# A change to a kernel

A Trainium2 kernel in raw Bass. Each change is traced through the code before it is run; then its result is given, and at the end why.

## The inputs

From the reference program:

~~~python
kernel_name = 'mk_decoder_preln_d2_seqx_r4_ca5b38'
~~~

The reference program's inputs, by name, type and shape:

~~~text
x: float32 [8, 112, 512]
ctx_2048: float32 [8, 375, 512]
mask_Bx1xSxS_fk0: float32 [8, 1, 112, 112]
mask_BxS2_bk0: bool [8, 375]
L0_attn_Wq: float32 [512, 32, 64]
L0_attn_bq: float32 [32, 64]
L0_attn_Wk: float32 [512, 8, 64]
L0_attn_bk: float32 [8, 64]
L0_attn_Wv: float32 [512, 8, 64]
L0_attn_bv: float32 [8, 64]
L0_attn_Wo: float32 [32, 64, 512]
L0_attn_bo: float32 [512]
L0_attn_sinks: float32 [32]
L0_xattn_Wq: float32 [512, 512]
L0_xattn_Wk: float32 [512, 512]
L0_xattn_Wv: float32 [512, 512]
L0_xattn_Wo: float32 [512, 512]
L0_xattn_gate: float32 [1, 32, 1, 1]
L0_ffn_router_logits: float32 [512, 8]
L0_ffn_gating_einsum: float32 [8, 2, 512, 512]
L0_ffn_linear: float32 [8, 512, 512]
L0_ffn_per_expert_scale: float32 [8]
L0_ffn_router_scale: float32 [512]
L1_attn_Wq: float32 [2048, 512]
L1_attn_Wk_down: float32 [64, 512]
L1_attn_Wk_up: float32 [512, 64]
L1_attn_Wv_down: float32 [96, 512]
L1_attn_Wv_up: float32 [512, 96]
L1_attn_k_anchor: float32 [512]
L1_attn_v_anchor: float32 [512]
L1_attn_Wo: float32 [512, 2048]
L1_ffn_amp_w: float32 [512, 512]
L1_ffn_amp_b: float32 [512]
L1_ffn_ph_w: float32 [512, 512]
L1_ffn_ph_b: float32 [512]
L1_ffn_ent_w: float32 [2, 512, 2048]
L1_ffn_ent_b: float32 [2, 2048]
L1_ffn_ent_pw: float32 [2, 2048, 512]
L1_ffn_ent_pb: float32 [2, 512]
L1_ffn_path_w: float32 [2, 2, 512, 512]
L1_ffn_path_b: float32 [2, 2, 512]
L1_ffn_phase: float32 [2, 2, 512]
L1_ffn_ln3_g: float32 [2, 512]
L1_ffn_ln3_b: float32 [2, 512]
L1_ffn_ln4_g: float32 [2, 512]
L1_ffn_ln4_b: float32 [2, 512]
~~~

## The kernel

This version passes the check below. Parts that the changes do not touch are left out, as marked.

~~~python
from contextlib import ExitStack
import numpy as np
import concourse.bass as bass
from concourse import mybir
F32 = mybir.dt.float32
U8 = mybir.dt.uint8
U32 = mybir.dt.uint32
ALU = mybir.AluOpType
ACT = mybir.ActivationFunctionType
AX = mybir.AxisListType
NBATCH = 8
S = 112
D = 512
SC = 375
KC = 125
UB = 2
NU = NBATCH // UB
UT = UB * S
FMIN = float(np.finfo(np.float32).min)
NT = NBATCH * S // 128
SLOTS = 128
FIRST, MORE = 8, 13
NBLK = FIRST + MORE
class Sems:
# ... lines 25 to 28 left out
    def of(self, name):
# ... lines 30 to 32 left out
    def up(self, name, key, by=1):
        self.n[name] = self.n.get(name, 0) + by
        assert (name, key) not in self.value, (name, key)
        self.value[name, key] = self.n[name]
        return self.of(name), by
    def landed(self, name, key):
        return self.up(name, key, 16)
    def at(self, name, key):
        return (self.of(name), 0) if self.counting else (self.of(name), self.counted[name, key])
# ... lines 42 to 46 left out
    def wait_ge(self, sem, value):
        if value > self.seen.get(sem.name, 0):
            self.seen[sem.name] = value
            self.e.wait_ge(sem, value)
class Counted:
    def then_inc(self, *a):
        return self
    def wait_ge(self, *a, **k):
        return self
    indirect_dma_start = matmul = transpose = activation = tensor_tensor = tensor_scalar = scalar_tensor_tensor = wait_ge
    tensor_reduce = tensor_copy = bn_stats = bn_aggr = reciprocal = memset = dma_start = wait_ge
def spread(main, fill, cost):
    out, spent, k = [], 0.0, 0
    every = sum(cost(s) for s in main) / max(1e-9, sum(cost(s) for s in fill)) if fill else 0.0
    due = 0.0
    for s in main:
        out.append(s)
        spent += cost(s)
        while k < len(fill) and due + cost(fill[k]) * every / 2 <= spent:
            out.append(fill[k])
            due += cost(fill[k]) * every
            k += 1
    return out + fill[k:]
CST = {}
def constants():
    parts = []
    def add(name, a):
        at = sum(p.shape[1] for p in parts)
# ... lines 75 to 106 left out
    spread = np.zeros((128, 512), f)
# ... lines 108 to 126 left out
NROW = 1608
ROW2 = ["ampb", "phb", "ph00", "ph01", "ph10", "ph11", "entpb0", "entpb1", "pb00", "pb01", "pb10", "pb11",
        "g30", "b30", "g31", "b31", "g40", "b40", "g41", "b41"]
WSLOTS = 10
# ... lines 131 to 135 left out
def cost(step):
    return COST.get(step[0], 0.0)
def rows(st, bs):
# ... lines 139 to 150 left out
def attend0(n):
    at = [(m // 4, m % 4) if 0 <= m < 4 * NU else None for m in (n, n - 1, n - 2)]
    here, behind, last = at
# ... lines 154 to 180 left out
def context(b):
    return [("ck", b, c) for c in range(4)] + [("cv", b, t) for t in range(3)]
# ... lines 183 to 189 left out
def attendx():
    gaps = []
    for n in range(len(TASKS) + 3):
        turns, tail, mine = [], [], shifts(n)
# ... lines 194 to 196 left out
        head = []
# ... lines 198 to 210 left out
    for b in range(NBATCH):
        for k, step in ((2, ("xd", b)), (3, ("xr", b)), (4, ("xb", b)), (5, ("xw", b))):
            head, tail = gaps[min(12 * (b + 1) + k, len(gaps) - 1)]
            if step[0] in ("xd", "xr") or 12 * (b + 1) + k >= len(gaps):
                tail.append(step)
            else:
                head.append(step)
# ... lines 218 to 227 stand in the diff
                nxt = norms(1, (b + 4, b + 5)) + nxt + turns(1, (b + 4, b + 5))
            fill, nxt = fill + nxt[:len(nxt) // 2], nxt[len(nxt) // 2:]
        elif b // UB + 1 < NU:
            fill = fill + nxt
# ... lines 232 to 236 left out
        for n in mine:
# ... lines 238 to 241 left out
            head, tail = gaps[n]
            due -= sum(cost(s) for s in head + tail)
            some = []
            while fill and (due > cost(fill[0]) / 2 or n == mine[-1]):
# ... lines 246 to 258 stand in the diff
        if j + 1 < NBLK:
            out += [("bt", j + 1), ("load", "rows", j + 3)]
# ... lines 261 to 270 stand in the diff
        ("kq1", u, c) for c in range(8)]
def attend1(n):
    at = [(m // 4, m % 4) if 0 <= m < 4 * NU else None for m in (n, n - 1, n - 2)]
    here, behind, last = at
# ... lines 275 to 294 left out
def readout():
    out, waves = [], (2, 3, 6, 7)
    for b in range(NBATCH + 3):
        if b + 1 < NBATCH:
            out += [("turn", 4, b + 1)]
        if b < NBATCH:
            out += [("r5", b)]
            if b + 2 < NBATCH:
                out += [("load", "c5t", b + 2)]
            if b + 2 < NBATCH:
                out += norms(4, (b + 2,))
        if b - 1 in waves:
            out += [("mode", waves.index(b - 1))]
        if b in waves:
            out += [("angle", waves.index(b))]
        if 1 <= b <= NBATCH:
            out += [("t5", b - 1), ("v5", b - 1)]
            if b + 1 < NBATCH:
                out += [("load", "c5", b + 1)]
        if b in waves:
            out += [("sine", waves.index(b))]
        if b >= 3:
            out += [("turn", 5, b - 3)] if b - 3 < NBATCH - 1 else []
# ... lines 318 to 334 stand in the diff
    out += [("load", "w0q", n) for n in range(4)] + [("load", "w0o", 0), ("load", "x", 2), ("load", "x", 3), ("load", "fill", 0)]
    out += rows(0, (0, 1)) + rows(0, (2, 3)) + project0(0)
    for u in range(NU - 1):
# ... lines 338 to 354 left out
    for u in range(NU):
        nxt = project1(u + 1) if u + 1 < NU else []
        if u + 2 < NU:
# ... lines 358 to 374 stand in the diff
        out.append(("bound", t) if t < 4 else ("wave", t - 4))
    out += [("wave", 3)] + [("bound", t) for t in range(4, NT)] + [("bcomb", 0), ("bcomb", 1), ("paths", 0)]
    steps = [(l, part, t) for l in range(2) for part in range(2) for t in range(NT)]
    last = len(steps) - 1
# ... lines 379 to 395 left out
ANY = (4, 5, 6, 7)
LOW = (4, 5, 6)
ALL = tuple(range(8))
# ... lines 399 to 405 stand in the diff
        return ALL if k == "kq0" and a[0] == 0 else ANY, 1, [("rope_in", (k, *a))]
    if k in ("vp0", "vp1"):
        return ALL if k == "vp0" and a[0] == 0 else ANY, 1, [("vproj", (k, *a))]
# ... lines 409 to 436 left out
    if k == "xr":
        return LOW, 1, [("rT", a)]
    if k == "xb":
        return LOW, 2, [("onorm", (*a, n)) for n in range(2)]
# ... lines 441 to 453 stand in the diff
        return (5, 6, 7), 1, [("r5m", a)]
    if k == "t5":
        return (5, 6, 7), 1, [("p5", a)]
# ... lines 457 to 463 stand in the diff
        z = 2 * (a[0] % 2)
        return (z, z + 1), 2, [("amp_in", a), ("ph_in", a)]
# ... lines 466 to 468 left out
        return (a[0] % 4,), 1, [("y", a[:1])]
    return (), 0, []
# ... lines 471 to 483 stand in the diff
        got = list(may) if len(may) == count else sorted(may, key=lambda m: (taken[m], m))[:count]
        bank[step] = got
        past[step] = [] if group else [frees[m] for m in got if frees[m]]
        for m, ev in zip(got, events):
            taken[m], frees[m] = n, ev
    return bank, past
# ... lines 490 to 496 stand in the diff
            return ctx.enter_context(nc.sbuf_tensor(name, shape, dt))
        sems = Sems(lambda name: ctx.enter_context(nc.semaphore(name)))
        up, at, landed = sems.up, sems.at, sems.landed
        order = build_order()
        bank_of, past_of = place(order)
        PS = ctx.enter_context(nc.psum_tensor("PS", [128, 8, 512], F32))
        x = sb("x", [128, NBATCH, D])
        xT = sb("xT", [128, 4, NBATCH * S])
        W = sb("W", [128, WSLOTS, 2048])
        R = sb("R", [128, RSIZE])
        cst = sb("cst", [128, NCST])
        col = sb("col", [128, NCOL])
        row = sb("row", [128, NROW])
# ... lines 510 to 526 left out
        def C(name, lo=0, hi=128):
            at_, n = CST[name]
            return cst[lo:hi, at_:at_ + n]
        def CL(name):
            at_, n = COLS[name]
            return col[:, at_:at_ + n]
# ... lines 533 to 536 left out
        place_ = [0]
        def carve(n):
            o = place_[0]
            place_[0] += n
            assert place_[0] <= RSIZE, place_[0]
            return R[:, o:o + n]
# ... lines 543 to 563 left out
        place_[0] = 0
# ... lines 565 to 575 left out
        place_[0] = half0
# ... lines 577 to 593 left out
        place_[0] = 0
        XN2 = carve(NBATCH * D).rearrange("p (b n) -> p b n", b=NBATCH)
        carve(2080)
        XB = carve(3 * D).rearrange("p (z n) -> p z n", z=3)
        BT = carve(2 * 4 * SLOTS).rearrange("p (z k n) -> p z k n", z=2, k=4)
# ... lines 599 to 607 stand in the diff
        xs_rows = nc.dram_tensor("xs_rows", (NBLK * SLOTS, D), F32, kind="Internal").ap()
        ys_rows = nc.dram_tensor("ys_rows", (NBLK * SLOTS, D), F32, kind="Internal").ap()
        place_[0] = 0
# ... lines 611 to 623 left out
        place_[0] = 0
        C5 = carve(2 * 1500).rearrange("p (z k n) -> p z k n", z=2, k=4)
        M5 = carve(2 * 1536).rearrange("p (z t n) -> p z t n", z=2, t=3)
        MF = carve(3000).rearrange("p (b n) -> p b n", b=8)
        NB = carve(2 * SC).rearrange("p (z n) -> p z n", z=2)
# ... lines 629 to 639 stand in the diff
        H = carve(NT * D).rearrange("p (t n) -> p t n", t=NT)
        TS = carve(4 * D).rearrange("p (k n) -> p k n", k=4)
        assert place_[0] <= keep
        W0 = W[:, 0, :].rearrange("p (k n) -> p k n", k=4)
        Wamp = [W0, W[:, 4, :].rearrange("p (k n) -> p k n", k=4)]
        def rb(name):
# ... lines 646 to 652 stand in the diff
        def tcol(t):
            return slice(t * 128, t * 128 + 128)
# ... lines 655 to 666 left out
        for n, step in enumerate([s for s in order if s[0] == "scale" and s[1] != 2]):
# ... lines 668 to 703 left out
        def out_of(step, which):
            return at(("even_out", "odd_out")[which % 2], step)
        def tensor(e, w):
# ... lines 707 to 710 left out
            def turn(st_, b):
# ... lines 712 to 794 left out
            def vx(b):
# ... lines 796 to 809 left out
            def cv(b, t):
# ... lines 811 to 851 left out
            def xv(b, c, par):
# ... lines 853 to 861 left out
            def xcv(b, c, par, t_):
# ... lines 863 to 876 left out
            def xb(b):
# ... lines 878 to 884 left out
            def xw(b):
# ... lines 886 to 891 left out
            def route():
# ... lines 893 to 899 left out
            def rank():
# ... lines 901 to 910 left out
            def bt(j):
# ... lines 912 to 952 left out
            def kq1(u, c):
# ... lines 954 to 960 left out
                o.then_inc(*up("proj", ("kq1", u, c)))
            def s1(u, n):
                m = bank(("s1", u, n))
                i, g, z = n // 2, n % 2, u % 2
                for j in range(4):
                    w.wait_ge(*at("rope", ("ku", u, g)))
                    w.wait_ge(*at("rope", ("kq1", u, 4 * g + j)))
# ... lines 968 to 973 left out
            def p1(u, n, r):
# ... lines 975 to 979 left out
                t.then_inc(*up("p_turned", ("p1", u, n, r)))
            def v1(u, n, r):
                m = bank(("v1", u, n, r))
                i, g, z = n // 2, n % 2, u % 2
                w.wait_ge(*out_of(("p1", u, n, r), r))
                w.wait_ge(*at("vproj", ("vp1", u, i)))
                kv = 2 * g + r
                e.matmul(PS[:, m, 0:448], LV[0:S, z, i, kv * 128:(kv + 1) * 128], LP[0:S, lp_slot["p1", u, n, r], :], start=True,
# ... lines 988 to 994 stand in the diff
                    o = e.matmul(PS[0:S, m, :], LOT[:, n % 2, c, :], Wlo[2 * g + c // 4][:, c % 4, :], start=c == 0, stop=c == 7)
                o.then_inc(*up("attended", ("w1", u, n)))
            def r5(b):
# ... lines 998 to 1002 left out
                o.then_inc(*up("scores", ("r5", b)))
            def t5(b):
# ... lines 1005 to 1008 left out
                t.then_inc(*up("p_turned", ("t5", b)))
            def v5(b):
# ... lines 1011 to 1014 left out
                o.then_inc(*up("values", ("v5", b)))
# ... lines 1016 to 1031 stand in the diff
                w.wait_ge(*at("d_ampph", 0))
                for b, *_ in parts_of(t):
# ... lines 1034 to 1037 left out
                    o.then_inc(*up("amped", (t, n)))
            def prod(n, l, part, t):
# ... lines 1040 to 1050 stand in the diff
            do = {"turn": turn, "turnh": turnh, "kq0": kq0, "vp0": vp0, "s0": s0, "p0": p0, "v0": v0, "w0": w0,
                  "pj": pj, "rt": rot, "vx": vx, "ck": ck, "cv": cv, "xs": xs, "xc": xc, "xt": xt, "xct": xct, "xv": xv,
                  "xcv": xcv, "xr": xr, "xb": xb, "xw": xw, "route": route, "rank": rank, "bt": bt, "gu": gu, "dn": dn, "td": td, "ku": ku, "vp1": vp1,
# ... lines 1054 to 1058 left out
        def vector(e, w):
# ... lines 1060 to 1072 left out
            def scale(st_, b):
                if st_ == 2:
                    w.wait_ge(*at("values", ("xv", 6, 3, 1)))
# ... lines 1076 to 1098 left out
            def m0(u, n, h):
# ... lines 1100 to 1147 left out
            def cv(b, t):
# ... lines 1149 to 1151 left out
                    e.tensor_copy(pairs(Vc[b % 2][0:KC, t, :]), by_pair(PS[0:KC, bank_of["cv", b, t][0], :])).then_inc(
                        *up("odd_out", ("cv", b, t)))
# ... lines 1154 to 1186 left out
                    e.tensor_copy(px_of[s][0:S, :], PS[0:S, bank_of[s][0], 0:448]).then_inc(*up("odd_out", s))
# ... lines 1188 to 1191 left out
                    e.tensor_copy(px_of[s][0:KC, :], PS[0:KC, bank_of[s][0], 0:448]).then_inc(*up("odd_out", s))
# ... lines 1193 to 1200 left out
            def xb(b):
# ... lines 1202 to 1210 left out
            def xw(b):
                add(("xw", b), b, at("x", ("w0", b // UB, 2 * (b % UB) + 1)))
            def route():
# ... lines 1214 to 1248 left out
            def rank():
# ... lines 1250 to 1281 left out
                e.tensor_tensor(r8(17), ranks, experts8(base[0:S]), ALU.add).then_inc(*up("slots", 0))
# ... lines 1283 to 1330 left out
            def bt(j):
# ... lines 1332 to 1334 left out
                e.tensor_copy(BT[:, j % 2, :, :], by4(PS[:, bank_of["bt", j][0], :])).then_inc(*up("bT", (j,)))
# ... lines 1336 to 1377 left out
            def p1(u, n, r):
                if r:
                    w.wait_ge(*at("p_turned", ("p1", u, n, r)))
                    e.tensor_copy(LP[0:S, lp_slot["p1", u, n, r], :], PS[0:S, bank_of["p1", u, n, r][0], 0:448]).then_inc(
                        *up("odd_out", ("p1", u, n, r)))
            def v1(u, n, r):
                if r:
                    w.wait_ge(*at("values", ("v1", u, n, r)))
                    e.tensor_copy(LOT[:, n % 2, 4:8, :], by4(PS[:, bank_of["v1", u, n, r][0], 0:448])).then_inc(
                        *up("odd_out", ("v1", u, n, r)))
            def w1(u, n):
                b = u * UB + n // 2
                add(("w1", u, n), b, at("x", ("w1", u, n - 1) if n % 2 else ("mix", b)))
            def mask5():
                w.wait_ge(*at("d_mu", 0))
                w.wait_ge(*at("scores", ("s1", NU - 1, 3)))
                w.wait_ge(*at("values", ("v1", NU - 2, 3, 1)))
                e.tensor_copy(MF[0:S, :, :], mu[0:S, :].rearrange("p (b n) -> p b n", b=8)).then_inc(*up("ent_sum", "mask"))
                w.wait_ge(*at("ent_sum", "mask"))
# ... lines 1397 to 1404 left out
            def angle(n):
                ph, v = RA[:, 2 + n, :], T5[:, 0, :]
                w.wait_ge(*at("d_rows2a", 0))
                if n:
                    w.wait_ge(*at("mode", n - 1))
# ... lines 1410 to 1415 left out
                e.scalar_tensor_tensor(ph, v, -float(2 * np.pi - 6.28125), ph, ALU.mult, ALU.add).then_inc(
                    *up("angle", ("m", n)))
            def mode(n):
                wave_end(RA[:, 2 + n, :], T5[:, 0, :], T5[:, 1, :], ("m", n)).then_inc(*up("mode", n))
# ... lines 1420 to 1433 stand in the diff
                w.wait_ge(*at("scores", ("r5", b)))
                e.tensor_tensor(sv, PS[0:S, bank_of["r5", b][0], 0:SC], MF[0:S, b, :], ALU.mult).then_inc(*up("r5m", (b,)))
# ... lines 1436 to 1441 left out
            def t5(b):
# ... lines 1443 to 1448 left out
            def v5(b):
                w.wait_ge(*at("values", ("v5", b)))
                w.wait_ge(*at("x", ("w1", b // UB, 2 * (b % UB) + 1)))
# ... lines 1452 to 1460 stand in the diff
                w.wait_ge(*at("amped", (t, 0)))
                e.tensor_tensor(amp_at(t), PS[:, ma, :], rb("ampb"), ALU.add).then_inc(*up("amp_in", (t,)))
                w.wait_ge(*at("amped", (t, 1)))
                e.tensor_tensor(H[:, t, :], PS[:, mp, :], rb("phb"), ALU.add).then_inc(*up("ph_in", (t,)))
            def wave(t):
                s_, c_ = wave_room(t)
                wave_end(H[:, t, :], s_, c_, ("w", t)).then_inc(*up("cos_sin", t))
            def paths(l):
                p0_, p1_ = (W[:, n + l, :].rearrange("p (k n) -> p k n", k=4) for n in (1, 5))
                m0, m1 = (rb(f"ph{l}{n}").unsqueeze(1).to_broadcast([128, 4, D]) for n in range(2))
                w.wait_ge(*at("mode", 3))
                w.wait_ge(*at(f"d_path{l + 1}", 0))
                e.tensor_tensor(p0_, p0_, m0, ALU.mult).then_inc(*own())
# ... lines 1474 to 1476 left out
            def prod(n, l, part, t):
# ... lines 1478 to 1480 left out
                e.tensor_tensor(y, PS[:, bank_of["prod", n, l, part, t][0], :], y, ALU.add).then_inc(*up("y", (n,)))
# ... lines 1482 to 1488 left out
                e.scalar_tensor_tensor(y, y, mv[:, t, 0:1], rb(f"g{3 + part}{l}"), ALU.subtract, ALU.mult).then_inc(
                    *up("gained", n))
            def fin(n, l, part, t):
                last = (l, part) == (1, 1)
                w.wait_ge(*at("gained", n))
                w.wait_ge(*at("rstd", ("h", n)))
                if last:
                    w.wait_ge(*at("x_beta", t))
                    to, of = amp_at(t), amp_at(t)
                else:
                    w.wait_ge(*at("turned", ("h", n)))
                    w.wait_ge(*at("biased", n))
                    to, of = H[:, t, :], rb(f"b{3 + part}{l}")
                e.scalar_tensor_tensor(to, TS[:, n % 4, :], rstd[:, t:t + 1], of, ALU.mult, ALU.add).then_inc(
                    *up("x", ("fin", t)) if last else up("h", n))
# ... lines 1504 to 1510 stand in the diff
            settled()
            for step in order:
# ... lines 1513 to 1516 left out
        def scalar(e, w):
            def turn(st_, b):
                w.wait_ge(*at("turned", (st_, b)))
                e.activation(xT[:, :, bcol(b)], by4(PS[:, bank_of["turn", st_, b][0], 0:4 * S]), ACT.Copy).then_inc(
                    *up("xT", (st_, b)))
                if st_ == 2:
                    if b:
                        w.wait_ge(*at("sq", (2, b - 1)))
                    e.activation(xn[0:S, 0, :], XN2[0:S, b, :], ACT.Square, accum_out=ss8[0:S, b:b + 1]).then_inc(
                        *up("sq", (2, b)))
            def turnh(n, l, part, t):
                w.wait_ge(*at("turned", ("h", n)))
                e.activation(xT[:, :, tcol(t)], by4(PS[:, bank_of["turnh", n, l, part, t][0], :]), ACT.Copy).then_inc(
                    *up("xT", ("h", n)))
            def m0(u, n, h):
                z, sm = n % 2, small[0:S, n % 2]
                w.wait_ge(*at("shift", (u, n, h)))
                if n >= 2 or u:
                    w.wait_ge(*at("p_turned", ("p0", *((u, n - 2) if n >= 2 else (u - 1, n + 2)), 3)))
# ... lines 1536 to 1554 left out
            def vx(b):
# ... lines 1556 to 1564 left out
            def cv(b, t):
# ... lines 1566 to 1601 left out
            def gate():
                w.wait_ge(*at("d_cst", 0))
                e.activation(tg[:, :], RW("gate", 128), ACT.Tanh).then_inc(*up("tg", 0))
            def route():
# ... lines 1606 to 1612 left out
            def dn(j):
# ... lines 1614 to 1616 left out
                e.activation(Y[:, j % 2, :], PS[:, bank_of["dn", j][0], :], ACT.Copy).then_inc(*up("y_out", (j,)))
            def td(u, n):
                m = (64, 96)[n]
                w.wait_ge(*at("proj", ("td", u, n)))
                e.activation(LT[0:m, n, :], PS[0:m, bank_of["td", u, n][0], 0:UT], ACT.Copy).then_inc(*up("td", (u, n)))
# ... lines 1622 to 1631 left out
            def p1(u, n, r):
                if r == 0:
                    w.wait_ge(*at("x", ("mix", NBATCH - 1)))
                    w.wait_ge(*at("p_turned", ("p1", u, n, r)))
                    e.activation(LP[0:S, lp_slot["p1", u, n, r], :], PS[0:S, bank_of["p1", u, n, r][0], 0:448],
                                 ACT.Copy).then_inc(*up("even_out", ("p1", u, n, r)))
            def v1(u, n, r):
                if r == 0:
                    w.wait_ge(*at("values", ("v1", u, n, r)))
                    e.activation(LOT[:, n % 2, 0:4, :], by4(PS[:, bank_of["v1", u, n, r][0], 0:448]), ACT.Copy).then_inc(
                        *up("even_out", ("v1", u, n, r)))
            def r5(b):
                w.wait_ge(*at("shift5", b))
                e.activation(S5[0:S, b % 2, :], S5[0:S, b % 2, :], ACT.Exp, bias=s5[0:S, b, 1:2], scale=scale5,
                             accum_out=s5[0:S, b, 2:3]).then_inc(*up("exp5", b))
            def t5(b):
# ... lines 1648 to 1659 stand in the diff
                w.wait_ge(*at("abs", event))
                e.activation(c_, c_, ACT.Sin, bias=C("halfpi", 0, v.shape[0]), scale=-scale / 2).then_inc(*up("sines", event))
            def sine(n):
                w.wait_ge(*at("angle", ("m", n)))
                sines(RA[:, 2 + n, :], T5[:, 0, :], T5[:, 1, :], 1.0, ("m", n))
            def bound(t):
# ... lines 1666 to 1669 left out
            def wave(t):
# ... lines 1671 to 1674 left out
                if t == 4:
                    w.wait_ge(*at("amped", (NT - 1, 1)))
# ... lines 1677 to 1683 stand in the diff
                    do[step[0]](*step[1:])
        def gpsimd(e, w):
# ... lines 1686 to 1690 left out
            def scale(st_, b):
# ... lines 1692 to 1695 left out
            def d0(u, n, h):
# ... lines 1697 to 1699 left out
                e.tensor_tensor(v, v, sm[:, 4, 8 * h:8 * h + 4].unsqueeze(2).to_broadcast([S, 4, S]), ALU.mult).then_inc(
# ... lines 1701 to 1722 left out
            def zeros_first():
                w.wait_ge(*at("attended", ("w0", NU - 2, 3)))
                w.wait_ge(*at("rope", ("kq0", NU - 1, 9)))
                e.memset(VX[0], 0.0).then_inc(*up("zeros", "x0"))
            def zeros():
                w.wait_ge(*at("x", ("w0", NU - 1, 3)))
# ... lines 1729 to 1731 left out
            def route():
                w.wait_ge(*at("var", 0))
                for n in range(8):
                    e.memset(rsl(rt, 9)[:, :, n:n + 1], 8.0 - n).then_inc(*up("rank", n))
                e.tensor_tensor(rt[0:S, 8, 8:16], rt[0:S, 8, 0:8], mhalf[0:S, 0:8], ALU.pow).then_inc(*up("rms", 0))
            def put(b):
                w.wait_ge(*at("slot_no", 0))
                w.wait_ge(*at("xn", (2, b)))
                w.wait_ge(*at("d_fill", 0))
                for n in range(2):
                    e.indirect_dma_start(xs_rows, bass.IndirectOffsetOnAxis(slot_no[0:S, 8 * n + b:8 * n + b + 1], 0),
                                         XN2[0:S, b, :], None).then_inc(*landed("d_put", (b, n)))
            def get(b):
                for z in range(2):
                    w.wait_ge(*at(f"d_y{z}", NBLK - 1 - (NBLK - 1 - z) % 2))
                if b >= 4:
                    w.wait_ge(*at("x", ("mix", b - 4)))
                for n in range(2):
                    e.indirect_dma_start(G[0:S, 2 * (b % 4) + n, :], None, ys_rows,
                                         bass.IndirectOffsetOnAxis(slot_no[0:S, 8 * n + b:8 * n + b + 1], 0)).then_inc(
                        *landed(f"d_get{b % 4}", (b, n)))
# ... lines 1753 to 1759 stand in the diff
                e.tensor_tensor(H[:, t, :], H[:, t, :], amp_at(t), ALU.mult).then_inc(*up("waved", t))
            def paths(l):
                w.wait_ge(*at("mode", 3))
                w.wait_ge(*at("d_rows2b", 0))
                for n in range(2):
                    e.tensor_tensor(rb(f"pb{l}{n}"), rb(f"pb{l}{n}"), rb(f"ph{l}{n}"), ALU.mult).then_inc(*up("pb", (l, n)))
                w.wait_ge(*at("pb", (l, 1)))
                e.tensor_tensor(rb(f"pb{l}0"), rb(f"pb{l}0"), rb(f"pb{l}1"), ALU.add).then_inc(*up("pb", (l, 2)))
            def turnh(n, l, part, t):
# ... lines 1769 to 1775 left out
                w.wait_ge(*at("entb", l) if part == 0 else at("pb", (l, 2)))
                e.tensor_tensor(TS[:, n % 4, :], H[:, t, :], rb(f"entpb{l}" if part == 0 else f"pb{l}0"), ALU.add).then_inc(
                    *up("biased", n))
            def xf(t):
                w.wait_ge(*at("d_xf", NT - 1))
                e.tensor_tensor(amp_at(t), amp_at(t), rb("b41"), ALU.add).then_inc(*up("x_beta", t))
# ... lines 1782 to 1797 left out
        def sync(e, w):
            def put(name, key, *pairs):
                for n, (d, s) in enumerate(pairs):
                    e.dma_start(d, s).then_inc(*landed(name, key if n == len(pairs) - 1 else (key, n)))
# ... lines 1802 to 1808 left out
            def load(what, *k):
# ... lines 1810 to 1820 left out
                elif what == "wx":
                    w.wait_ge(*at("proj", ("kq0", NU - 1, 9)))
                    put(f"d_q{n}", "wx", (W[:, n:n + 1, :], a["wx"][:, n:n + 1, :]))
                elif what == "ct":
                    w.wait_ge(*at("context", ("cv", n - 1, 2)) if n else at("proj", ("kq0", NU - 1, 9)))
                    put("d_ct", n, (CT, a["ctxT"][n]))
                elif what == "mask":
                    w.wait_ge(*at("x", ("w0", NU - 1, 3)))
# ... lines 1829 to 1838 stand in the diff
                    w.wait_ge(*at("expert_no", 0))
                    if not sems.counting:
# ... lines 1841 to 1844 left out
                elif what in ("gu", "dn"):
                    if n < NBLK:
                        w.wait_ge(*at("upped" if what == "gu" else "expert", n - 3))
                        expert_load(what, n, a["we"][n if n < FIRST else 0 if sems.counting else chosen[n - FIRST]])
                elif what == "rows":
                    if n < NBLK:
                        w.wait_ge(*at("d_put", (NBATCH - 1, 1)))
                        if n >= 3:
                            w.wait_ge(*at("b_turned", n - 3))
                        put(f"d_rows{n % 3}", n, (XB[:, n % 3, :], xs_rows[SLOTS * n:SLOTS * n + SLOTS, :]))
                elif what == "y":
# ... lines 1856 to 1881 stand in the diff
                    w.wait_ge(*at("ent_sum", (1, last)))
                    if n == 0:
# ... lines 1884 to 1887 left out
                elif what == "mu":
                    w.wait_ge(*at("expert", NBLK - 1))
                    put("d_mu", 0, (mu[0:S, :], a["cmask"]))
                elif what == "c5t":
                    w.wait_ge(*at("scores", ("r5", n - 2) if n >= 2 else ("s1", NU - 2, 3)))
                    put(f"d_c5{n % 2}", ("t", n), (C5[:, n % 2], a["ctxT"][n]))
                elif what == "c5":
                    w.wait_ge(*at("values", ("v5", n - 2)) if n >= 2 else at("scores", ("s1", NU - 1, 3)))
                    put(f"d_c5{n % 2}", n, (M5[0:KC, n % 2], a["ctx"][n]))
                elif what == "rows2a":
                    w.wait_ge(*at("x", ("w1", NU - 1, 3)))
                    put("d_rows2a", 0, (RA, a["rows2"][:, 0:6, :]))
                elif what == "rows2b":
                    w.wait_ge(*at("x", ("v5", NBATCH - 1)))
                    w.wait_ge(*at("mode", 3))
# ... lines 1903 to 1936 left out
def slots(w):
    return np.ascontiguousarray(w.reshape(128, -1, 2048))
def layout(i):
# ... lines 1940 to 1984 left out
    rows = [i["L0_attn_bv"].ravel(), i["L0_attn_bo"], i["L0_attn_sinks"], i["L0_xattn_gate"].ravel(),
# ... lines 1986 to 1999 left out
~~~

## The check

Each version is built for the chip and then run in the instruction-level simulator with its race detector on. The run must end, and the outputs must be finite and agree with the reference within bounds. A version can fail by a data race, a semaphore race, a deadlock, NaN or inf, wrong values, a read of memory that it has not written, or a refusal by the build. The simulator fills memory that was never written with NaN and refuses most reads of bytes that still belong to an earlier tile.

## Change 1, to the kernel above

~~~diff
--- before.py
+++ after.py
@@ -218,10 +218,13 @@
             if step[0] == "xw":
                 tail.append(("stats", 2, b))
     return gaps
+def part(ks, l=0):
+    return [("ent", l, k, m) for k in ks for m in (0, 2)]
+FRONT = 12
 def cross():
     out, gaps = [], attendx()
     for b in range(NBATCH):
-        fill = context(b + 1) + [("load", "ct", b + 2)] * (b + 2 < NBATCH) + [("vx", b + 1)] if b + 1 < NBATCH else [("load", "we", 0)]
+        fill = context(b + 1) + [("load", "ct", b + 2)] * (b + 2 < NBATCH) + [("vx", b + 1)] if b + 1 < NBATCH else [("load", "front", j) for j in (1, 2, 0)]
         if b % UB == 0 and b // UB + 1 < NU:
             nxt = projectx(b // UB + 1)
             if b + 5 < NBATCH:
@@ -246,13 +249,16 @@
                 due -= cost(fill[0])
                 some.append(fill.pop(0))
             out += head + some + tail
+    at_end = {("xv", 7, 3, 1): part([0]), ("xb", 7): part([1, 2]), ("xw", 7): part([3])}
     for head, tail in gaps[len(TASKS):]:
-        out += head + tail
+        for s in head + tail:
+            out += [s] + at_end.get(s, [])
     return out
 def experts():
-    out = [("load", "we", 1), ("load", "we", 2), ("load", "w1s", 0), ("scale", 2, 7), ("turn", 2, 7), ("route",), ("rank",)]
-    out += [("put", b) for b in range(NBATCH)] + [("load", "experts", 0)] + [("load", "rows", j) for j in range(3)]
-    out.append(("bt", 0))
+    out = [("load", "front", 3), ("load", "we", 0), ("load", "w1s", 0), ("scale", 2, 7), ("turn", 2, 7), ("route",)] + part([4]) + [("rank",)]
+    out += part(range(5, FRONT)) + [("ea", 0, k) for k in range(FRONT)] + [("put", b) for b in range(NBATCH)]
+    out += [("load", "we", 1), ("load", "experts", 0)] + [("load", "rows", j) for j in range(3)] + [("load", "we", 2)]
+    out += [("bt", 0), ("pc", 0), ("pc", 2)]
     for j in range(NBLK + 1):
         if j < NBLK:
             out += [("gu", j), ("load", "gu", j + 3)]
@@ -261,10 +267,11 @@
         if j:
             out += [("dn", j - 1), ("load", "dn", j + 2), ("load", "y", j - 1)]
         if j == NBLK - 2:
-            out += [("load", "w1q", 0), ("load", "w1q", 1), ("load", "w1o", 0)]
+            out += [("load", "back", 0), ("load", "w1q", 3)]
         if j == NBLK - 1:
-            out += [("load", "w1o", 1), ("load", "w1o", 2), ("load", "w1q", 2), ("load", "w1o", 3)]
-    out.append(("load", "w1q", 3))
+            out += [("load", "back", 1), ("load", "w1q", 0), ("load", "w1q", 1)] + [("ea", 0, k) for k in range(FRONT, 16)]
+    out += [("load", "w1q", 2), ("load", "w1o", 2), ("load", "w1o", 3), ("load", "w1o", 0), ("load", "w1o", 1)]
+    out += part(range(FRONT, 16)) + [("wc", 0, 0), ("wc", 0, 2)]
     return out + [("get", b) for b in range(4)]
 def project1(u):
     return [("td", u, 0), ("td", u, 1), ("ku", u, 0), ("ku", u, 1)] + [("vp1", u, i) for i in range(UB)] + [
@@ -318,17 +325,15 @@
         if 2 <= b < NBATCH + 2:
             out += norms(5, (b - 2,))
     return out + [("turn", 5, NBATCH - 1)]
-def products(l):
+def products():
     out = []
     for k in range(16):
-        j = (1, 2, 0, 3)[k // 4]
-        for m in (0, 2):
-            out += [("ent", l, k, m)] + [("wc", l, m)] * (k == 15)
-        out.append(("ea", l, k))
-        if (l, k) == (1, 2):
+        out += part([k], 1) + [("wc", 1, m) for m in (0, 2)] * (k == 15)
+        out.append(("ea", 1, k))
+        if k == 2:
             out.append(("eb", 0))
         if k % 4 == 3:
-            out.append(("load", "ent", 1, j) if l == 0 else ("load", "rest", j))
+            out.append(("load", "rest", (1, 2, 0, 3)[k // 4]))
     return out
 def build_order():
     out = [("load", "x", 0), ("load", "cst", 0), ("load", "w0kv", 0), ("load", "x", 1)]
@@ -358,17 +363,14 @@
             bs = (2 * u + 4, 2 * u + 5)
             nxt = norms(3, bs) + nxt[:6] + turns(3, bs) + nxt[6:]
         if u == NU - 1:
-            out += [("load", "c5t", 0), ("load", "ent", 0, 1), ("load", "c5t", 1), ("load", "ent", 0, 2)]
+            out += [("load", "c5t", 0), ("load", "ent", 1, 1), ("load", "c5t", 1), ("load", "ent", 1, 2)]
             nxt = norms(4, (0, 1)) + turns(4, (0,))
         out += spread([s for n in range(4) for s in attend1(4 * u + n)], nxt, cost)
     out += [("load", "c5", 0), ("load", "c5", 1), ("mu",)]
     out += attend1(4 * NU) + attend1(4 * NU + 1)
-    out += [("load", "ent", 0, 0), ("load", "ent", 0, 3), ("load", "rows2a", 0)]
-    fill = readout()
-    half = fill.index(("r5", 4))
-    for l, some in ((0, fill[:half]), (1, fill[half:])):
-        steps = products(l)
-        out += spread(steps[:-6], some, cost) + steps[-6:]
+    out += [("load", "ent", 1, 0), ("load", "ent", 1, 3), ("load", "rows2a", 0)]
+    steps = products()
+    out += spread(steps[:-6], readout(), cost) + steps[-6:]
     out += [("load", "rows2b", 0)]
     for t in range(NT):
         out += [("eb", 1)] * (t == 1) + [("amp", t)]
@@ -399,7 +401,7 @@
 def psum_use(step, late):
     k, a = step[0], step[1:]
     if k == "turn":
-        at = {0: ALL if a[1] < 2 else ANY, 1: ANY if a[1] < 2 else LOW, 2: LOW, 3: ALL if a[1] < 2 else ANY, 4: (5, 6, 7),
+        at = {0: ALL if a[1] < 2 else ANY, 1: ANY if a[1] < 2 else LOW, 2: LOW, 3: ANY, 4: (5, 6, 7),
               5: (4 + a[1] % 2,)}[a[0]]
         return at, 1, [("xT", a)]
     if k in ("kq0", "kq1", "ku"):
@@ -441,13 +443,13 @@
     if k == "xw":
         return LOW, 1, [("x", step)]
     if k == "route":
-        return ALL, 1, [("logits", a)]
+        return ANY, 1, [("logits", a)]
     if k == "rank":
-        return ALL, 2, [("slots", 0), ("counts", 0)]
+        return ANY, 2, [("slots", 0), ("counts", 0)]
     if k == "bt":
-        return ALL, 1, [("bT", a)]
+        return ALL if a[0] > 1 else ANY, 1, [("bT", a)]
     if k == "gu":
-        return ALL, 2, [("gelu", a), ("gate", a)]
+        return ALL if a[0] else ANY, 2, [("gelu", a), ("gate", a)]
     if k == "dn":
         return ALL, 1, [("y_out", a)]
     if k == "r5":
@@ -457,7 +459,8 @@
     if k == "v5":
         return (5, 6, 7), 1, [("x", step)]
     if k == "ent":
-        return (a[2], a[2] + 1), 2, [("even_out", ("wc", a[0], a[2])), ("odd_out", ("wc", a[0], a[2] + 1))]
+        of = ("pc", a[2]) if a[0] == 0 and a[1] < FRONT else ("wc", a[0], a[2])
+        return (a[2], a[2] + 1), 2, [("even_out", of), ("odd_out", of)]
     if k == "eb":
         return (4,), 1, [("bc", a)]
     if k == "amp":
@@ -471,13 +474,15 @@
 def turned_by(step):
     k, b, c, par = step[:4]
     return par if k == "xt" else int(step[4] == 2)
+def chunk_starts(l):
+    return (0,) if l else (0, FRONT)
 def place(order):
     bank, past = {}, {}
     taken, frees = [-1] * 8, [None] * 8
     late = False
     for n, step in enumerate(order):
         late = late or step == ("load", "mask", 0)
-        group = step[0] == "ent" and step[2] > 0
+        group = step[0] == "ent" and step[2] not in chunk_starts(step[1])
         may, count, events = psum_use(step, late)
         if not count:
             continue
@@ -490,7 +495,7 @@
 WSLOTS = 10
 RSIZE = 18784
 LQS, LOS = [1, 2, 6, 8], [0, 3, 4, 9]
-GROUPS = [(0, 1, 2), (3, 4, 9), (6, 7, 8)]
+GROUPS = [(3, 7, 8), (0, 1, 2), (4, 6, 9)]
 def program(nc, a, out):
     with ExitStack() as ctx:
         def sb(name, shape, dt=F32):
@@ -599,9 +604,11 @@
         GS = carve(D)
         GA = carve(2 * 4 * SLOTS).rearrange("p (z k n) -> p z k n", z=2, k=4)
         Y = carve(2 * D).rearrange("p (z n) -> p z n", z=2)
-        assert place_[0] <= RSIZE - 8 * D - 24 * 64
-        rt = R[:, RSIZE - 8 * D - 24 * 64:RSIZE - 8 * D].rearrange("p (z n) -> p z n", z=24)
-        G = R[:, RSIZE - 8 * D:RSIZE].rearrange("p (z n) -> p z n", z=8)
+        assert place_[0] <= RSIZE - 9 * D - 24 * 64
+        rt = R[:, RSIZE - 9 * D - 24 * 64:RSIZE - 9 * D].rearrange("p (z n) -> p z n", z=24)
+        G = R[:, RSIZE - 9 * D:RSIZE - D].rearrange("p (z n) -> p z n", z=8)
+        BC0 = R[:, RSIZE - D:RSIZE]
+        PW = XN2[:, 0:4, :]
         slot_no, expert_no = rt[:, 12, 0:16].bitcast(U32), rt[:, 12, 16:16 + MORE].bitcast(U32)
         def gate_up(g, k, lo):
             return W[:, GROUPS[g][k // 2], (k % 2) * 1024 + lo:(k % 2) * 1024 + lo + 128]
@@ -629,11 +636,14 @@
         T5 = carve(2 * D).rearrange("p (k n) -> p k n", k=2)
         S5 = carve(2 * SC).rearrange("p (z n) -> p z n", z=2)
         P5 = carve(2 * 3 * S).rearrange("p (z t n) -> p z t n", z=2, t=3)
-        mu = W[:, 7, 0:8 * SC // 4].bitcast(U8)
+        mu = row[:, 0:8 * SC // 4].bitcast(U8)
         keep = max(place_[0], 13312)
         place_[0] = keep
-        BC = carve(2 * D).rearrange("p (k n) -> p k n", k=2)
+        BC = [BC0, carve(D)]
+        carve(D)
         RA = carve(6 * D).rearrange("p (k n) -> p k n", k=6)
+        def ent_at(l, j):
+            return (j, (4, 5, 6, 8)[j]) if l else ((4, 9), (0, 1), (2, 6), (3, 0))[j]
         scale5 = float(np.float32(1.0) / np.sqrt(np.float32(512)))
         place_[0] = 0
         RB = carve(14 * D).rearrange("p (k n) -> p k n", k=14)
@@ -646,7 +656,7 @@
             n = ROW2.index(name)
             return RA[:, n, :] if n < 6 else RB[:, n - 6, :]
         def amp_at(t):
-            return W[:, 3 + 4 * (t // 4), (t % 4) * D:(t % 4 + 1) * D]
+            return W[:, 3 + 5 * (t // 4), (t % 4) * D:(t % 4 + 1) * D]
         def wave_room(t):
             z = t % 2
             return [(TS if t < 4 else W0)[:, 2 * z + n, :] for n in range(2)]
@@ -988,7 +998,7 @@
                          stop=True).then_inc(*up("values", ("v1", u, n, r)))
             def w1(u, n):
                 m, g = bank(("w1", u, n)), n % 2
-                w.wait_ge(*at("d_w1o", 3))
+                w.wait_ge(*at("d_w1o", 1))
                 for r in range(2):
                     w.wait_ge(*out_of(("v1", u, n, r), r))
                 for c in range(8):
@@ -1016,16 +1026,18 @@
             def ent(l, k, m0):
                 bank(("ent", l, k, m0))
                 j, kk = (1, 2, 0, 3)[k // 4], k % 4
+                wt, pw = ent_at(l, j)
                 w.wait_ge(*at(f"d_ent{j}", l))
+                starts = chunk_starts(l)
                 for m in (m0, m0 + 1):
-                    o = e.matmul(PS[:, m, :], W[:, j, kk * D + m * 128:kk * D + (m + 1) * 128],
-                                 W[:, 4 + j, kk * D:(kk + 1) * D], start=k == 0, stop=k == 15)
-                if m0 or k == 15:
-                    o.then_inc(*up("product", (l, k) if m0 else (l, "half")))
+                    o = e.matmul(PS[:, m, :], W[:, wt, kk * D + m * 128:kk * D + (m + 1) * 128],
+                                 W[:, pw, kk * D:(kk + 1) * D], start=k in starts, stop=k + 1 in (*starts, 16))
+                if m0 or k + 1 in (*starts, 16):
+                    o.then_inc(*up("product", (l, k) if m0 else (l, k, "half")))
             def eb(l):
                 m = bank(("eb", l))
                 w.wait_ge(*at("ent_sum", (l, 15)))
-                e.matmul(PS[:, m, :], C("one").to_broadcast([128, 128]), BC[:, l, :], start=True, stop=True).then_inc(
+                e.matmul(PS[:, m, :], C("one").to_broadcast([128, 128]), BC[l], start=True, stop=True).then_inc(
                     *up("product", (l, 16)))
             def amp(t):
                 bank(("amp", t))
@@ -1040,11 +1052,11 @@
                 m = bank(("prod", n, l, part, t))
                 w.wait_ge(*at("xT", ("h", n)))
                 if part == 0:
-                    w.wait_ge(*out_of(("wc", l, 2), 2))
-                    w.wait_ge(*out_of(("wc", l, 3), 3))
+                    for n_ in range(2):
+                        w.wait_ge(*out_of(("wc", l, 2), n_))
                 else:
                     w.wait_ge(*at("paths", l))
-                wk = W[:, 8 + l if part == 0 else 1 + l, :].rearrange("p (k n) -> p k n", k=4)
+                wk = W[:, (7, 9)[l] if part == 0 else 1 + l, :].rearrange("p (k n) -> p k n", k=4)
                 for k in range(4):
                     o = e.matmul(PS[:, m, :], xT[:, k, tcol(t)], wk[:, k, :], start=k == 0, stop=k == 3)
                 o.then_inc(*up("mixed", n))
@@ -1420,14 +1432,15 @@
             def ea(l, k):
                 j, kk = (1, 2, 0, 3)[k // 4], k % 4
                 n = 16 * l + 4 * j + kk
-                v, bias = W[:, 4 + j, kk * D:(kk + 1) * D], CL("entb")[:, n:n + 1]
+                v, bias = W[:, ent_at(l, j)[1], kk * D:(kk + 1) * D], CL("entb")[:, n:n + 1]
                 w.wait_ge(*at(f"d_ent{j}", l))
                 if k == 0:
-                    w.wait_ge(*at("p_turned", ("p1", NU - 1, 3, 1)))
-                    e.tensor_scalar(BC[:, l, :], v, bias, None, ALU.mult).then_inc(*up("ent_sum", (l, k)))
+                    if l:
+                        w.wait_ge(*at("p_turned", ("p1", NU - 1, 3, 1)))
+                    e.tensor_scalar(BC[l], v, bias, None, ALU.mult).then_inc(*up("ent_sum", (l, k)))
                     return
                 w.wait_ge(*at("ent_sum", (l, k - 1)))
-                e.scalar_tensor_tensor(BC[:, l, :], v, bias, BC[:, l, :], ALU.mult, ALU.add).then_inc(*up("ent_sum", (l, k)))
+                e.scalar_tensor_tensor(BC[l], v, bias, BC[l], ALU.mult, ALU.add).then_inc(*up("ent_sum", (l, k)))
             def r5(b):
                 z, sv = b % 2, S5[0:S, b % 2, :]
                 e.tensor_scalar(NB[0:S, z, :], MF[0:S, b, :], -1.0, 1e30, ALU.add, ALU.mult)
@@ -1452,9 +1465,20 @@
                 settled()
                 e.scalar_tensor_tensor(x[0:S, b, :], PS[0:S, bank_of["v5", b][0], :], s5[0:S, b, 2:3], x[0:S, b, :],
                                        ALU.mult, ALU.add).then_inc(*up("x", ("v5", b)))
+            def pc(m):
+                w.wait_ge(*at("d_put", (NBATCH - 1, 1)))
+                w.wait_ge(*at("product", (0, FRONT - 1) if m else (0, FRONT - 1, "half")))
+                e.tensor_copy(PW[:, m + 1, :], PS[:, m + 1, :]).then_inc(*up("odd_out", ("pc", m)))
             def wc(l, m):
-                w.wait_ge(*at("product", (l, 15 if m else "half")))
-                e.tensor_copy(W[:, 8 + l, m * 512 + 512:m * 512 + 1024], PS[:, m + 1, :]).then_inc(*up("odd_out", ("wc", l, m + 1)))
+                w.wait_ge(*at("product", (l, 15) if m else (l, 15, "half")))
+                if l == 0:
+                    w.wait_ge(*out_of(("pc", m), 0))
+                    w.wait_ge(*out_of(("pc", m), 1))
+                    for n in range(2):
+                        e.tensor_tensor(W[:, 7, (m + n) * 512:(m + n + 1) * 512], PS[:, m + n, :], PW[:, m + n, :], ALU.add).then_inc(
+                            *up(("even_out", "odd_out")[n], ("wc", l, m)))
+                    return
+                e.tensor_copy(W[:, 9, m * 512 + 512:m * 512 + 1024], PS[:, m + 1, :]).then_inc(*up("odd_out", ("wc", l, m)))
             def amp(t):
                 ma, mp = bank_of["amp", t]
                 w.wait_ge(*at("d_rows2a", 0))
@@ -1504,7 +1528,7 @@
             do = {"stats": stats, "scale": scale, "vp0": vp0, "m0": m0, "d0": d0, "p0": p0, "v0": v0, "w0": w0, "rt": rot,
                   "ck": ck, "cv": cv, "xm": xm, "cm": cm, "xt": xt, "xct": xct, "xd": xd, "xb": xb, "xw": xw,
                   "route": route, "rank": rank, "bt": bt, "gu": gu, "mix": mix, "vp1": vp1, "c1": c1, "d1": d1, "p1": p1, "v1": v1, "w1": w1,
-                  "mu": mask5, "angle": angle, "mode": mode, "ea": ea, "r5": r5, "t5": t5, "v5": v5, "wc": wc, "amp": amp, "wave": wave,
+                  "mu": mask5, "angle": angle, "mode": mode, "ea": ea, "r5": r5, "t5": t5, "v5": v5, "pc": pc, "wc": wc, "amp": amp, "wave": wave,
                   "paths": paths, "prod": prod, "fin": fin}
             wr()
             e.tensor_scalar(nsink[:, :], row[:, ROWS["sinks"][0]:ROWS["sinks"][0] + 32], -1.0, None, ALU.mult).then_inc(*own())
@@ -1648,12 +1672,17 @@
                 w.wait_ge(*at("p_turned", ("t5", b)))
                 e.activation(P5[0:KC, b % 2, :, :].rearrange("p t n -> p (t n)"), PS[0:KC, bank_of["t5", b][0], 0:3 * S],
                              ACT.Copy).then_inc(*up("p5", (b,)))
+            def pc(m):
+                w.wait_ge(*at("d_put", (NBATCH - 1, 1)))
+                w.wait_ge(*at("product", (0, FRONT - 1) if m else (0, FRONT - 1, "half")))
+                e.activation(PW[:, m, :], PS[:, m, :], ACT.Copy).then_inc(*up("even_out", ("pc", m)))
             def wc(l, m):
-                w.wait_ge(*at("product", (l, 15 if m else "half")))
-                e.activation(W[:, 8 + l, m * 512:m * 512 + 512], PS[:, m, :], ACT.Copy).then_inc(*up("even_out", ("wc", l, m)))
+                if l:
+                    w.wait_ge(*at("product", (l, 15) if m else (l, 15, "half")))
+                    e.activation(W[:, 9, m * 512:m * 512 + 512], PS[:, m, :], ACT.Copy).then_inc(*up("even_out", ("wc", l, m)))
             def eb(l):
                 w.wait_ge(*at("product", (l, 16)))
-                e.activation(BC[:, l, :], PS[:, bank_of["eb", l][0], :], ACT.Copy).then_inc(*up("bc", (l,)))
+                e.activation(BC[l], PS[:, bank_of["eb", l][0], :], ACT.Copy).then_inc(*up("bc", (l,)))
             def sines(v, s_, c_, scale, event):
                 e.activation(s_, v, ACT.Sin, scale=scale / 2)
                 e.activation(c_, v, ACT.Abs).then_inc(*up("abs", event))
@@ -1677,7 +1706,7 @@
                 sines(H[:, t, :], s_, c_, float(np.pi), ("w", t))
             do = {"turn": turn, "turnh": turnh, "m0": m0, "v0": v0, "pj": pj, "vx": vx, "ck": ck, "cv": cv, "xe": xe,
                   "ce": ce, "xt": xt, "xct": xct, "xu": xu, "xr": xr, "route": route, "gu": gu, "dn": dn, "td": td, "c1": c1, "p1": p1,
-                  "v1": v1, "r5": r5, "t5": t5, "wc": wc, "eb": eb, "sine": sine, "bound": bound, "wave": wave}
+                  "v1": v1, "r5": r5, "t5": t5, "pc": pc, "wc": wc, "eb": eb, "sine": sine, "bound": bound, "wave": wave}
             gate()
             for step in order:
                 if step[0] in do:
@@ -1753,7 +1782,7 @@
             def bcomb(l):
                 w.wait_ge(*at("d_rows2b", 0))
                 w.wait_ge(*at("bc", (l,)))
-                e.tensor_tensor(rb(f"entpb{l}"), BC[:, l, :], rb(f"entpb{l}"), ALU.add).then_inc(*up("entb", l))
+                e.tensor_tensor(rb(f"entpb{l}"), BC[l], rb(f"entpb{l}"), ALU.add).then_inc(*up("entb", l))
             def wave(t):
                 w.wait_ge(*at("cos_sin", t))
                 w.wait_ge(*at("sigmoid", t))
@@ -1829,10 +1858,26 @@
                     put("d_mask", 0, (MK[0:S], a["mask"]))
                 elif what == "fill":
                     put("d_fill", 0, *((xs_rows[896 * z:896 * z + 896, :], a["x"].rearrange("p b n -> (p b) n")) for z in range(3)))
+                elif what == "front":
+                    wt, pw = ent_at(0, n % 3)
+                    if n == 1:
+                        w.wait_ge(*at("context", ("cv", 7, 2)))
+                        w.wait_ge(*at("proj", ("vx", 7)))
+                        w.wait_ge(*at("values", ("xcv", 6, 3, 1, 2)))
+                    if n == 3:
+                        w.wait_ge(*at("attended", ("xw", 7)))
+                        put("d_ent0", 0, (W[:, pw, :], a["entpw"][0][:, 0, :]))
+                    elif n == 0:
+                        put("d_ent0", "w", (W[:, wt, :], a["entwT"][0][:, 0, :]))
+                    else:
+                        put(f"d_ent{n}", 0, (W[:, wt, :], a["entwT"][0][:, n, :]), (W[:, pw, :], a["entpw"][0][:, n, :]))
+                elif what == "back":
+                    w.wait_ge(*at("upped", NBLK - 3 + n))
+                    put("d_ent3", 0 if n else "w", (W[:, ent_at(0, 3)[n], :], a[("entwT", "entpw")[n]][0][:, 3, :]))
                 elif what == "we":
-                    w.wait_ge(*(at("attended", ("xw", 7)) if n else at("context", ("cv", 7, 2))))
-                    if n == 0:
-                        w.wait_ge(*at("proj", ("vx", 7)))
+                    w.wait_ge(*at("attended", ("xw", 7)) if n == 0 else at("product", (0, 4 * n + 3)))
+                    if n:
+                        w.wait_ge(*at("ent_sum", (0, 4 * n + 3)))
                     expert_load("gu", n, a["we"][n])
                     expert_load("dn", n, a["we"][n])
                 elif what == "experts":
@@ -1856,26 +1901,25 @@
                     w.wait_ge(*at("y_out", (n,)))
                     put(f"d_y{n % 2}", n, (ys_rows[SLOTS * n:SLOTS * n + SLOTS, :], Y[:, n % 2, :]))
                 elif what == "w1q":
-                    w.wait_ge(*at("expert", NBLK - 3 if n < 2 else NBLK - 1) if n % 2 else at("upped", NBLK - 3 if n == 0 else NBLK - 1))
+                    w.wait_ge(*(at("upped", NBLK - 2), at("expert", NBLK - 2), at("upped", NBLK - 1), at("expert", NBLK - 3))[n])
                     put(f"d_q{n}", "w1q", (W[:, LQS[n]:LQS[n] + 1, :], a["w1q"][:, n:n + 1, :]))
                 elif what == "w1s":
                     w.wait_ge(*at("attended", ("xw", 7)))
                     put("d_w1s", 0, (W[:, 5, 0:1664], a["w1s"]))
                 elif what == "w1o":
-                    w.wait_ge(*at("expert", NBLK - 2) if n == 3 else at("upped", NBLK - 3 if n == 0 else NBLK - 2))
+                    if n >= 2:
+                        w.wait_ge(*at("upped" if n == 2 else "expert", NBLK - 1))
+                    else:
+                        w.wait_ge(*at("product", (0, 15)))
+                        w.wait_ge(*at("ent_sum", (0, 15)))
                     put("d_w1o", n, (W[:, LOS[n]:LOS[n] + 1, :], a["w1o"][:, n:n + 1, :]))
                 elif what == "ent":
                     l, j = k
-                    if l == 1:
-                        last = 4 * (1, 2, 0, 3).index(j) + 3
-                        w.wait_ge(*at("product", (0, last)))
-                        w.wait_ge(*at("ent_sum", (0, last)))
-                    else:
-                        w.wait_ge(*at("proj", ("kq1", NU - 1, 7)))
-                        if j in (0, 3):
-                            w.wait_ge(*at("attended", ("w1", NU - 1, 3)))
-                            w.wait_ge(*at("ent_sum", "mask"))
-                    put(f"d_ent{j}", l, (W[:, j, :], a["entwT"][l][:, j, :]), (W[:, 4 + j, :], a["entpw"][l][:, j, :]))
+                    wt, pw = ent_at(l, j)
+                    w.wait_ge(*at("proj", ("kq1", NU - 1, 7)))
+                    if j in (0, 3):
+                        w.wait_ge(*at("attended", ("w1", NU - 1, 3)))
+                    put(f"d_ent{j}", l, (W[:, wt, :], a["entwT"][l][:, j, :]), (W[:, pw, :], a["entpw"][l][:, j, :]))
                 elif what == "rest" and n < 3:
                     last = 4 * (1, 2, 0, 3).index(n) + 3
                     w.wait_ge(*at("product", (1, last)))
~~~

### Trace

1. Hunks in the diff's order.
- `part`, `FRONT = 12`, `cross`, `at_end`: layer 0 `ent` matmuls k=0..3 move into the end of cross attention; `front` loads replace `we` 0.
- `experts`: k=4..11, `ea`, `pc`, `back` loads, k=12..15 and `wc` 0.
- `products` and `build_order`: of the `ent`, `ea` and `wc` steps only layer 1's remain there.
- `psum_use`, `place`: `route`, `rank`, early `bt` and `gu` leave banks 0-3; layer 0 has chunk starts 0 and 12.
- `GROUPS`, `rt`, `G`, `BC0`, `PW`, `mu`, `BC`, `ent_at`, `amp_at`: storage moves.
- PE `w1`, `ent`, `eb`, `prod`: new keys and slots.
- DVE `ea`, `pc`, `wc`; ACT `pc`, `wc`, `eb`; GpSimd `bcomb`.
- Sync: `front`, `back`, `we`, `w1q`, `w1o`, `ent`.

2. Are the early slots free? `front` 1 writes W0 and W1, `front` 2 W2 and W6, `front` 0 W4, and `front` 3 W9 after `attended` of `("xw", 7)`. `front` 1 waits for `cv 7 2`, `vx 7` and `xcv 6 3 1 2`, and the later two follow on the same issuing queue. The lines that say what W4 and W6 hold in cross attention are left out, so that part stays open.

3. Do the DMA counts hold? `d_ent1` gets two DMAs, 32 for key 0. `d_ent0` gets "w" (16), then key 0 (32). `d_ent3` gets the same from `back` 0 and 1. Every layer 0 wait is on the full 32, so an early partial count cannot pass; the DMA engine page of the Trainium skill says that only the full count means landed.

4. Are expert reloads safe? `we` 1 writes (0,1,2) after `product` and `ent_sum` (0,7), the last readers of j=1 and j=2. `we` 2 writes (4,6,9) after (0,11), which covers j=0. `back` 0 writes W3 after `upped` 18, and 18 % 3 = 0 is group (3,7,8). `back` 1 writes W0 after `upped` 19, group (0,1,2). `w1q` 3 writes W8 after `expert` 18; `w1q` 0 takes W1 after `upped` 19, `w1q` 1 W2 after `expert` 19, and `w1q` 2 W6 after `upped` 20. `w1o` 0 and 1 take W0 and W3 after `(0, 15)`. These match.

5. PSUM chunks: for l=0, `starts` is (0, 12). k=0 starts, k=11 stops, k=12 starts, k=15 stops. Half events exist at k=11 and k=15, and `pc` and `wc` ask for exactly those keys. Meanwhile `route`, `rank`, `bt` 0 and 1 and `gu` 0 are held to ANY = (4,5,6,7), and `pc` precedes `gu` 1 in the order. The banks themselves are kept.

6. Storage: `BC0` is R[18272:18784]. `RA` now starts at 13312 + 1024 = 14336 and ends at 17408, clear of it. `G` is 14176..18272 and `rt` 12640..14176. `PW` is R[0:2048], written after all 16 scatters have landed. Layer 1 attention carves are left out, so their overlap with `BC0` stays open. `mu` takes 750 words of `row`; the reader lines for those rows are left out as well.

7. Operands: `wc` 0 adds PSUM and SBUF on DVE, one PSUM input, fp32 output to SBUF. That is legal. `pc` copies are legal on both engines.

8. Who increments each semaphore? `up` does `self.n[name] = self.n.get(name, 0) + by` and stores that running sum as the value for the key. It takes no engine. Each engine body runs its own whole `for step in order:` loop, so values are assigned engine body by engine body. This gives true counts only if one engine increments a name. In the printed lines before the change ACT alone increments `even_out` (`p1` r=0, `v1` r=0, old `wc`), and DVE alone increments `odd_out`.

9. The new DVE `wc` for l=0 runs `up(("even_out", "odd_out")[n], ("wc", l, m))`. With n=0 it increments `even_out` from DVE, twice in all, for m=0 and m=2. ACT's `wc` skips l=0. So `even_out` now has two incrementing engines, although the numbering is one running sum.

10. Which numbers result? The bodies are defined in the order `tensor`, `vector`, `scalar`. The code that invokes them is left out. If they are invoked in that order, DVE's two events get values 1 and 2, and ACT's i-th event gets i + 2. At run time ACT comes first, and its i-th event only brings the semaphore to i.

11. Does that merely delay, or stop? Take `pc`. Let ACT's `even_out` event for `("pc", 2)` be its P-th. Its recorded value is P + 2. DVE's `wc(0, 2)` executes `w.wait_ge(*out_of(("pc", m), 0))`, thus `even_out` ≥ P + 2. ACT has no `even_out` step between `pc` and layer 1, and DVE has added at most one from `wc(0, 0)`. Even that one lies behind a wait for P + 1, with only P available. DVE waits for its own later increment. No schedule escapes that.

12. PE meets the shift earlier. An early PE step that needs ACT's first `even_out` event waits for `even_out` ≥ 3, while ACT can add only for pieces PE has already issued. Whether two further pieces are in flight depends on `attend0` lines that are left out. Banks 0 and 2 reused by `gu` 1 and later blocks would also await P + 1 or P + 2. The hang in step 11 is the latest possible one.

13. What if `scalar` were numbered before `vector`? ACT then keeps 1..N, and DVE's events get N+1 and N+2. At run time DVE's two increments come before layer 1's ACT ones, so the values recorded for layer 1's ACT events are two too low. Neither numbering is sound; the definition order favours the first.

14. Remaining keys: `prod` waits `even_out` and `odd_out` of `("wc", l, 2)`, and both keys exist. `ent_sum` stays on DVE alone and `product` on PE alone. `amp_at` uses W3 and W8 after `amped`, behind all `ent` matmuls. Nothing here is met earlier.

15. Weighing: the open storage points need a particular hidden layout. The two-engine `even_out` breaks the printed counter itself. Under the defined body order, waits exceed what ACT can supply, ending in a stop. The forecast is a deadlock.

Verdict before the run: it deadlocks (chance of passing: 7 in 100).

### Result

The version deadlocked.

~~~text
DeadlockException: Deadlock detected!
simulate(): machine quiescent with 41 timeline(s) still parked — deadlock:
  core 0 I-13069: parked on SemWait { wait: SyncWait { sync_type: semaphore, id: 213, ant_name: Some("shift"), wait_mode: sem_ge_imm, wait_value: Some(6), wait_reg: None }, receive_overhead_ns: 8 }
  core 0 I-15176: parked on SemWait { wait: SyncWait { sync_type: semaphore, id: 215, ant_name: Some("recip0"), wait_mode: sem_ge_imm, wait_value: Some(5), wait_reg: None }, receive_overhead_ns: 35 }
[cut]
~~~

## Trying a fix

Steps 9 to 12 found it: DVE's `wc` for layer 0 shares ACT's `even_out`. The waits on `shift` 6 and `recip0` 5 fit step 12's early stop; the rest is cut, so that link is likely. Both sums need keys on DVE's `odd_out`, including `prod` and `psum_use`.

~~~diff
--- before.py
+++ after.py
@@ -460,5 +460,7 @@
         return (5, 6, 7), 1, [("x", step)]
     if k == "ent":
-        of = ("pc", a[2]) if a[0] == 0 and a[1] < FRONT else ("wc", a[0], a[2])
+        if a[0] == 0 and a[1] >= FRONT:
+            return (a[2], a[2] + 1), 2, [("odd_out", ("wc", 0, a[2] + n)) for n in range(2)]
+        of = ("pc", a[2]) if a[0] == 0 else ("wc", a[0], a[2])
         return (a[2], a[2] + 1), 2, [("even_out", of), ("odd_out", of)]
     if k == "eb":
@@ -1054,5 +1056,5 @@
                 if part == 0:
                     for n_ in range(2):
-                        w.wait_ge(*out_of(("wc", l, 2), n_))
+                        w.wait_ge(*(out_of(("wc", l, 2), n_) if l else out_of(("wc", 0, 2 + n_), 1)))
                 else:
                     w.wait_ge(*at("paths", l))
@@ -1477,5 +1479,5 @@
                     for n in range(2):
                         e.tensor_tensor(W[:, 7, (m + n) * 512:(m + n + 1) * 512], PS[:, m + n, :], PW[:, m + n, :], ALU.add).then_inc(
-                            *up(("even_out", "odd_out")[n], ("wc", l, m)))
+                            *up("odd_out", ("wc", l, m + n)))
                     return
                 e.tensor_copy(W[:, 9, m * 512 + 512:m * 512 + 1024], PS[:, m + 1, :]).then_inc(*up("odd_out", ("wc", l, m)))
~~~

`even_out` is again counted by ACT alone and `odd_out` by DVE alone, in each engine's own order. The four layer 0 keys are distinct, and both `prod` and the bank reuse ask for them by those names. The early stop hid everything later: the early loads into W4 and W6, `BC0` and `mu` against storage in left-out lines. Those are the main risk; the printed waits for slot reuse agree. Chance of passing: 77 in 100.

The patched version passed the check.

The pass bears out the cause: with `even_out` raised by ACT alone, the early stop is gone. The patch cures the fault and gives up no overlap or part of the change; its three edits ran only together, and the patched version was not run on a chip. The cause's "Both sums need keys on DVE's `odd_out`" is too strong: a separate semaphore raised by DVE alone could also serve. The tie to step 12 is a guess: the rest of the message is cut, and the lines that raise `shift` and `recip0` and part of `attend0` are left out.

## Why change 1 failed

The deciding rule comes from the code: `up` keeps one running sum per name, so a recorded value holds only while the increments numbered up to it come at run time before those numbered after it. One engine's program order gives that for its compute increments; with two engines, waits would have to give it. Before the change the printed lines had one engine per name: ACT alone raised `even_out` and DVE alone `odd_out`. With step 10's numbering a chip would stall too (not run), since step 11's wait exceeds any count its increments can supply.

The trace in hindsight. Steps 8 to 10 decided it, and step 11 recounts correctly. Step 8's "only if one engine increments a name" is too strict: two engines also give true counts where waits keep their increments in the numbered order, and here none does. Step 10 assumed the call order from the definitions, and step 12 left the early stop open because `attend0` is partly left out; the small counts in the message fit that order and an early stop. Step 13 is about the other numbering, which was not run; the patched version has DVE off `even_out`, so it has neither numbering's fault. The storage doubts of steps 2 and 6 are settled for the simulator by the patched version, whose edits touch no storage.

To carry over. When work moves to another engine in code that numbers semaphore values by a running sum per name, list which engine bodies increment each name. A second incrementer is sound where waits make the increments come in the numbered order; otherwise one whose body is numbered first shifts the recorded values of every event of the other, even those far earlier in the run.
